# A change to a kernel

A Trainium2 kernel in raw Bass. Each change is traced through the code before it is run; then its result is given, and at the end why.

## The inputs

From the reference program:

~~~python
kernel_name = 'mk_seq_postln_d2_jaxref_r8_5dfd17'
~~~

The reference program's inputs, by name, type and shape:

~~~text
L0_attn_x: float32 [2, 1024, 128]
L0_attn_basis_q: float32 [32, 128]
L0_attn_phase_q: float32 [128, 32]
L0_attn_amp_q: float32 [128, 32]
L0_attn_basis_k: float32 [32, 128]
L0_attn_phase_k: float32 [128, 32]
L0_attn_amp_k: float32 [128, 32]
L0_attn_basis_v: float32 [32, 128]
L0_attn_phase_v: float32 [128, 32]
L0_attn_amp_v: float32 [128, 32]
L0_attn_basis_o: float32 [32, 128]
L0_attn_phase_o: float32 [128, 32]
L0_attn_amp_o: float32 [128, 32]
L0_ffn_router_w: float32 [128, 8]
L0_ffn_w1: float32 [8, 128, 512]
L0_ffn_b1: float32 [8, 512]
L0_ffn_w2: float32 [8, 512, 128]
L0_ffn_b2: float32 [8, 128]
L0_ffn_sw1: float32 [128, 512]
L0_ffn_sb1: float32 [512]
L0_ffn_sw2: float32 [512, 128]
L0_ffn_sb2: float32 [128]
L1_attn_W_in: float32 [128, 512]
L1_attn_conv_w: float32 [256, 1, 4]
L1_attn_conv_b: float32 [256]
L1_attn_W_x: float32 [256, 40]
L1_attn_W_dt: float32 [8, 256]
L1_attn_b_dt: float32 [256]
L1_attn_A_log: float32 [256, 16]
L1_attn_D: float32 [256]
L1_attn_W_out: float32 [256, 128]
L1_ffn_cn_w1: float32 [128, 128]
L1_ffn_cn_b1: float32 [128]
L1_ffn_cn_w2: float32 [128, 64]
L1_ffn_cn_b2: float32 [64]
L1_ffn_cn_w3: float32 [64, 32]
L1_ffn_cn_b3: float32 [32]
L1_ffn_cn_w4: float32 [32, 1]
L1_ffn_cn_b4: float32 [1]
L1_ffn_gc_w1: float32 [128, 64]
L1_ffn_gc_b1: float32 [64]
L1_ffn_gc_w2: float32 [64, 32]
L1_ffn_gc_b2: float32 [32]
L1_ffn_gc_w3: float32 [32, 1]
L1_ffn_gc_b3: float32 [1]
L1_ffn_adaptive_range: float32 [1]
~~~

## The kernel

This version passes the check below. Parts that the changes do not touch are left out, as marked.

~~~python
from contextlib import ExitStack
import concourse.bass as bass
from concourse import mybir
F32 = mybir.dt.float32
BF16 = mybir.dt.bfloat16
I32 = mybir.dt.int32
ALU = mybir.AluOpType
ACT = mybir.ActivationFunctionType
AX = mybir.AxisListType.X
P = 128
B, L, C = 2, 1024, 128
NTOK = B * L
NT = NTOK // P
CH = 512
NCH = NTOK // CH
HEADS, HD, HARM = 16, 8, 32
# ... lines 17 to 29 left out
EXP, FF, CAP = 8, 512, 640
FT, ST = FF // P, CAP // P
SLOTS = EXP * CAP
# ... lines 33 to 35 left out
DIN, ST_N, TAPS, RANK = 256, 16, 4, 8
DT = DIN // P
SCANS = B * DT * ST_N
HRING = 4
# ... lines 40 to 61 left out
def build(nc, a, out):
    ctx = ExitStack()
    with ctx:
        def sb(name, shape, dt=F32):
            return ctx.enter_context(nc.sbuf_tensor(name, shape, dt))
        def sem(name):
            return ctx.enter_context(nc.semaphore(name))
        def dram(name, shape, dt=F32):
            return nc.dram_tensor(name, shape, dt, kind="Internal").ap()
        pair = [ctx.enter_context(nc.psum_tensor(f"pair{i}", [P, 2 * CH], F32)) for i in range(4)]
        bank = [pair[i // 2][:, (i % 2) * CH:(i % 2 + 1) * CH] for i in range(8)]
        ring_bank, pv_bank, st_pair = bank[0:3], bank[3], pair[2:4]
# ... lines 74 to 76 left out
        slot_x_d = dram("slot_x_d", [SLOTS + NTOK, C + 1])
        picked_d = dram("picked_d", [2 * NTOK + SLOTS, C])
        b_rows_d = dram("b_rows_d", [B, ST_N, L])
        brow = sb("brow", [BROWS, P])
        biasT = sb("biasT", [P, BROWS])
        zero = sb("zero", [P, SLOTS // P // 4 * (C + 1)])
# ... lines 83 to 86 left out
        xT = sb("xT", [P, NTOK])
# ... lines 88 to 93 left out
        expand = sb("expand", [P, B * 4, P])
        AR = sb("arena", [P, ARENA])
        used = [0]
        def ar(nfloat):
            at = used[0]
            used[0] += nfloat
            assert used[0] <= ARENA, used[0]
            return AR[:, at:at + nfloat]
        q_split = ar(3 * NTOK // 2).bitcast(BF16).rearrange("p (a n) -> p a n", a=3)
        k_split = ar(3 * NTOK // 2).bitcast(BF16).rearrange("p (a n) -> p a n", a=3)
        resid = ar(NTOK).rearrange("p (c n) -> p c n", c=4)
# ... lines 105 to 118 left out
        used[0] = 0
        o_par = ar(2 * NTOK).rearrange("p (s n) -> p s n", s=2)
        den = ar(2 * L // 4).rearrange("p (s n) -> p s n", s=2)
        onorm = ar(NTOK)
        used[0] = 7 * NTOK
        acc = ar(NTOK).rearrange("p (t c) -> p t c", t=NT)
        picked = ar(2 * NTOK).rearrange("p (w t c) -> p w t c", w=2, t=NT)
        used[0] = 0
# ... lines 127 to 136 left out
        b2all = sb("b2all", [P, EXP, C])
        rw = sb("rw", [P, EXP])
        before = sb("before", [P, P], BF16)
# ... lines 140 to 145 left out
        RW = {n: sb("rw_" + n, [P, 2, EXP, NT]) for n in ("mask", "incl", "pos", "keep", "t")}
        mask_b = sb("mask_b", [P, 2, EXP, NT], BF16)
        rt = sb("rt", [P, 6, NT])
        rt2 = sb("rt2", [P, 6, 2, NT])
        cap1 = sb("cap1", [P, EXP])
        slot_i = sb("slot_i", [P, 2, NT], I32)
        slot_n = sb("slot_n", [P, EXP, ST])
        second = sb("second", [P, EXP, ST])
        vacant = sb("vacant", [P, EXP, ST])
        number = sb("number", [P, 2, ST])
        vrow = sb("vrow", [P, ST])
        back_i = sb("back_i", [P, 2, ST], I32)
        used[0] = 0
        uu = ar(B * DT * L).rearrange("p (g n) -> p g n", g=B * DT)
        delta = ar(B * DT * L).rearrange("p (g n) -> p g n", g=B * DT)
        du = ar(B * DT * L).rearrange("p (g n) -> p g n", g=B * DT)
        gate = ar(B * DT * L).rearrange("p (g n) -> p g n", g=B * DT)
        bc_parts = ar(NTOK // 2).bitcast(BF16)
        low = xT[:, :]
        sp_l = ar(4 * L).rearrange("p (s n) -> p s n", s=4)
        ring0 = used[0]
        hh = ar(HRING * L).rearrange("p (s n) -> p s n", s=HRING)
# ... lines 168 to 178 stand in the diff
        m2 = ar(2 * CH).rearrange("p (g n) -> p g n", g=2)
        m3 = ar(CH)
        tf = ar(NTOK).rearrange("p (c n) -> p c n", c=NCH)
        tw_in = ar(NTOK).rearrange("p (c n) -> p c n", c=NCH)
# ... lines 183 to 189 stand in the diff
        wx3 = sb("wx3", [P, DT, 104])
        wdt = sb("wdt", [P, DIN])
        alog = sb("alog", [P, DT, ST_N])
        wout = sb("wout", [P, DT, C])
        sel = sb("sel", [96, 2 * ST_N, P], BF16)
        cw1, cw2, cw3, cw4 = (sb(f"cw{j + 1}", [P, n]) for j, n in enumerate((P, P // 2, P // 4, 1)))
        cb2, cb3, cb4 = sb("cb2", [P, 1]), sb("cb3", [P, 1]), sb("cb4", [P, 1])
        gw = [sb(f"gw{j}", sh) for j, sh in ((1, [P, 64]), (2, [64, 32]), (3, [32, 1]))]
        gb1, gb2, gb3 = sb("gb1", [64, 1]), sb("gb2", [32, 1]), sb("gb3", [P, 1])
        w4b, gw3b = sb("w4b", [P, P]), sb("gw3b", [32, P])
        rng = sb("rng", [P, 1])
        sgn = sb("sgn", [P, 1])
        gmean = sb("gmean", [P, 2, B])
        g1, g2, gf = sb("g1", [64, B]), sb("g2", [32, B]), sb("gf", [P, B])
        c_in = sb("c_in", [P, 4, B])
        ln_stats = sb("ln_stats", [P, NT, 6])
        lnv = sb("lnv", [P, NT, 2])
        lnb = sb("lnb", [P, NT])
        def one(tile, g):
            return tile[:, bass.ds(g, 1), :].rearrange("p o n -> p (o n)")
        S = {}
        def s_(name):
            if name not in S:
                S[name] = sem(name)
            return S[name]
# ... lines 215 to 227 left out
        def ln_late(dve, v, ch, t0, n, count):
            dve.wait_ge(s_("ln_sqrt"), count)
            ch(v.reciprocal(lnv[:, t0:t0 + n, 1], lnv[:, t0:t0 + n, 1]))
            for t in range(t0, t0 + n):
                v.tensor_scalar(xres[:, t, :], xres[:, t, :], lnv[:, t, 0:1], lnv[:, t, 1:2], ALU.subtract, ALU.mult)\
# ... lines 233 to 236 left out
        def ln_apply(act, sc, gi, count, ready):
            act.wait_ge(s_("ln_scale"), count)
            for t in range(4 * gi, 4 * gi + 4):
                sc.activation(xres[:, t, :], xres[:, t, :], ACT.Identity, bias=lnb[:, t:t + 1], scale=lnv[:, t, 1:2])\
# ... lines 241 to 246 left out
        def _(sp):
# ... lines 248 to 251 left out
            for row, n, src in ((B1_ROW, 32, a["L0_ffn_b1"].rearrange("e (f p) -> (e f) p", p=P)),
# ... lines 253 to 257 left out
                sp.dma_start(brow[row:row + n, :], src).then_inc(s_("brow_loaded"), 16)
# ... lines 259 to 262 left out
            sp.dma_start(b2all[:, :, :], bass.AP(tensor=a["L0_ffn_b2"].tensor, offset=0, ap=[[0, P], [C, EXP], [1, C]]))\
# ... lines 264 to 266 left out
            for dst, src in ((win[:, :], a[m + "W_in"]),
                             (convw[:, :, :], bass.AP(tensor=a[m + "conv_w"].tensor, offset=0, ap=[[TAPS, P], [P * TAPS, DT], [1, TAPS]])),
                             (wx[:, :, :], a[m + "W_x"].rearrange("(t p) c -> p t c", p=P)),
                             (wdt[96:96 + RANK, :], a[m + "W_dt"]),
                             (alog[:, :, :], a[m + "A_log"].rearrange("(t p) c -> p t c", p=P)),
                             (wout[:, :, :], a[m + "W_out"].rearrange("(t p) c -> p t c", p=P))):
                sp.dma_start(dst, src).then_inc(s_("mixer_loaded"), 16)
# ... lines 274 to 277 left out
            for dst, src in [(cw1[:, :], a[f + "cn_w1"]), (cw2[:, :], a[f + "cn_w2"])] + \
# ... lines 279 to 286 left out
                sp.dma_start(dst, src).then_inc(s_("net_loaded"), 16)
# ... lines 288 to 315 left out
            def load_heads(u, n, loaded):
                row, b = (u % HEADS) * HD, u // HEADS
                for par in range(2):
                    src = bass.AP(tensor=head_out_d.tensor, offset=(u * 2 + par) * (HD + 1) * L,
                                  ap=[[2 * (HD + 1) * L, n], [L, HD], [1, L]])
                    sp.dma_start(o_par[row:row + n * HD, par, b * L:(b + 1) * L], src).then_inc(s_(loaded), 16)
            def load_dens(b, loaded):
                for par in range(2):
                    src = bass.AP(tensor=head_out_d.tensor, offset=((b * HEADS * 2 + par) * (HD + 1) + HD) * L,
                                  ap=[[L // 4, 4], [2 * (HD + 1) * L, HEADS], [1, L // 4]])
                    sp.dma_start(den[64 * b:64 * b + 64, par, :], src).then_inc(s_(loaded), 16)
# ... lines 327 to 381 left out
                                                      ap=[[C + 1, P], [P * (C + 1), ST], [1, C + 1]]))\
                    .then_inc(s_(f"slots_loaded{s}"), 16)
            sp.wait_ge(s_("onorm_ready"), 4)
            for e in range(2):
                load_weights(e, e)
            sp.wait_ge(s_("scattered"), 2 * NT * 16)
            for e in range(2):
                load_slots(e, e)
            def expert_io(i, s):
                e = 2 * i + s
                sp.wait_ge(s_("xeT_done"), e + 1)
                sp.wait_ge(s_("number_kept"), e + 1)
                load_slots(e + 2, s)
                sp.wait_ge(s_("ye_ready"), e + 2)
                load_weights(e + 2, s)
            with sp.Fori(0, EXP // 2 - 1) as i:
                for s in range(2):
                    expert_io(i, s)
            for s in range(2):
                sp.wait_ge(s_(f"ye_stored{s}"), EXP // 2 * ST * 16)
            for gi in range(4):
                for w in range(2):
# ... lines 404 to 419 stand in the diff
                    sp.dma_start(tw_in[dst:dst + 64, 2 * h:2 * h + 2, :].rearrange("p c n -> p (c n)"),
                                 xT[src:src + 64, h * L:(h + 1) * L]).then_inc(s_(f"loaded{h}"), 16)
            for i in range(CYCLES):
                for h in range(B):
                    twist(i, h)
            for gi in range(4):
                if gi < 3:
                    sp.wait_ge(s_("early_ready"), 36 + 4 * gi + 4)
                else:
                    sp.wait_ge(s_("late_ready"), 16)
                sp.dma_start(out[gi // 2, (gi % 2) * CH:(gi % 2 + 1) * CH, :].rearrange("(t p) c -> p t c", p=P),
                             xres[:, 4 * gi:4 * gi + 4, :]).then_inc(s_("out_stored"), 16)
            sp.wait_ge(s_("out_stored"), 4 * 16)
        @block.gpsimd
        def _(pool):
            g = nc.gpsimd
            ch = Chain(pool, s_("pool_chain"))
            ch(g.memset(ident[:], 0.0))
            g.affine_select(out=ident[:], in_=ident[:], compare_op=ALU.not_equal, fill=1.0, base=0,
                            pattern=[[-1, P]], channel_multiplier=1).then_inc(s_("ident_ready"), 1)
            ch(g.iota(xnum[:, :, C:C + 1].rearrange("p t o -> p (t o)"), pattern=[[P, NT]], base=1, channel_multiplier=1,
                      allow_small_or_imprecise_dtypes=True))
# ... lines 442 to 453 left out
            def stage_v(u, s):
                src = vtok[:, :, :, :, :].rearrange("p b h k d -> p (b h) k d")
                return g.tensor_copy(vst[:, s, :, 0:HD], src[:, bass.ds(u, 1), :, :].rearrange("p o k d -> p (o k) d"))
# ... lines 457 to 490 left out
            ch.mark(g.memset(zero[:], 0.0))
# ... lines 492 to 503 left out
            ch.mark(g.iota(vacant[:], pattern=[[CAP, EXP], [P, ST]], base=NTOK + 1, channel_multiplier=1,
# ... lines 505 to 513 left out
            def clear_sel(q):
                ch(g.affine_select(out=sel[:], in_=sel[:], compare_op=ALU.not_equal, fill=1.0, base=-32 * q,
                                   pattern=[[-1, 2 * ST_N], [0, P]], channel_multiplier=1))
            def make_expand():
                flat = expand[:, :, :].rearrange("p q m -> p (q m)")
                ch(g.memset(expand[:], 1.0))
# ... lines 520 to 568 left out
                pool.wait_ge(s_("ye_ready"), 2 * i + s + 2)
                pool.sem_inc(s_("pool_waited"), 1)
                for k in range(ST):
                    scatter_y(s, k)
                if reused:
                    pool.wait_ge(s_(f"ye_stored{s}"), ST * 16 * (i + 1))
                    pool.sem_inc(s_("ye_left"), 1)
            with pool.Fori(0, EXP // 2 - 1) as i:
                for s in range(2):
                    scatter_expert(i, s)
            scatter_expert(EXP // 2 - 1, 0, False)
            pool.wait_ge(s_("back_ready"), EXP + 1)
            for k in range(ST):
                pool.wait_ge(s_("ye_ready"), EXP + 1 + k)
                scatter_y(1, k)
            for gi in range(2, 4):
                pool.wait_ge(s_("first_scaled"), gi - 1)
                ag = acc[:, 4 * gi:4 * gi + 4, :]
                g.tensor_tensor(ag, ag, picked[:, 0, 4 * gi:4 * gi + 4, :], ALU.add).then_inc(s_("first_added"), 1)
            pool.wait_ge(s_("mixer_loaded"), 6 * 16)
            for k in range(3):
                ch.mark(g.tensor_copy(wx3[:, :, 32 * k:32 * k + 32], wx[:, :, RANK:RANK + 2 * ST_N]))
# ... lines 591 to 610 stand in the diff
                if q > 0 and n == 0:
                    pool.wait_ge(s_("later_terms"), 2 * q)
                pool.wait_ge(s_(f"b_spread{k % HRING}"), 16 * (k // HRING + 1))
                if k >= HRING:
# ... lines 615 to 625 stand in the diff
            sc = nc.scalar
            ch = Chain(act, s_("act_chain"))
            def load_x(b):
                act.dma_start(xres[:, b * 8:b * 8 + 8, :],
                              a["L0_attn_x"][b].rearrange("(t p) c -> p t c", p=P)).then_inc(s_(f"x_loaded{b}"), 16)
            load_x(0)
            for j, n in enumerate("qkvo"):
                act.dma_start(basis[32 * j:32 * j + 32, :], a[f"L0_attn_basis_{n}"]).then_inc(s_("basis_loaded"), 16)
            load_x(1)
            act.wait_ge(s_("args_ready"), 1)
            sc.activation(wtmp[:, 1, :], wtmp[:, 0, :], ACT.Sin).then_inc(s_("sin_done"), 1)
            for c in (0, 2):
                act.wait_ge(s_("xT_done"), c + 1)
                sc.copy(xT[:, c * CH:(c + 1) * CH], bank[c][:, :]).then_inc(s_("xT_copied_a"), 1)
            def part1(n):
                split, w, c = split_chunk(n)
                act.wait_ge(s_("qk_done"), n + 1)
                sc.copy(split[:, 0, c * CH:(c + 1) * CH], bank[4 * w + c][:, :]).then_inc(s_("part1_done"), 1)
            def part2(n):
                split, w, c = split_chunk(n)
                act.wait_ge(s_("resid_done"), n + 1)
                sc.copy(split[:, 1, c * CH:(c + 1) * CH], resid[:, n % 4, :]).then_inc(s_("part2_done"), 1)
# ... lines 648 to 652 left out
            for c in range(NCH):
                act.wait_ge(s_("v_done"), c + 1)
                b, t0 = c // 2, 4 * (c % 2)
                sc.copy(vtok[:, b, :, t0:t0 + 4, :].rearrange("p h k d -> p k h d"),
                        bank[c][:, :].rearrange("p (k h d) -> p k h d", k=4, h=HEADS)).then_inc(s_("v_copied"), 1)
            act.wait_ge(s_("constants_ready"), 1)
            for k in range(4):
                act.dma_start(slot_x_d[k * (SLOTS // 4):(k + 1) * (SLOTS // 4), :].rearrange("(p r) c -> p (r c)", p=P),
                             zero[:, :]).then_inc(s_("rows_zeroed"), 16)
            for k in range(4):
                act.dma_start(picked_d[k * (NTOK // 2):(k + 1) * (NTOK // 2), :].rearrange("(p r) c -> p (r c)", p=P),
                             zero[:, 0:NTOK // 2 // P * C]).then_inc(s_("rows_zeroed"), 16)
            def exps(G, kt, w):
                act.wait_ge(s_("st_done"), G + 2)
                act.wait_ge(s_("probs_free"), G + 1)
                sc.activation(probs[:, kt % NPROB, :], st_pair[kt % 2][:, :], ACT.Exp, scale=SCALE)\
# ... lines 669 to 672 left out
            def unit(i, s, last):
# ... lines 674 to 680 left out
                sc.copy(pvs[:, s % 2, :], pv_bank).then_inc(s_("pv_copied"), 1)
# ... lines 682 to 692 left out
            for b in range(B):
# ... lines 694 to 698 left out
                for c in (2 * b, 2 * b + 1):
                    act.wait_ge(s_("xT_done"), 1 * NCH + c + 1)
                    sc.copy(xT[:, c * CH:(c + 1) * CH], bank[c][:, :]).then_inc(s_("x_turned"), 1)
# ... lines 702 to 704 left out
            for c in range(NCH):
                if c >= 2:
                    act.wait_ge(s_("shared_done"), c - 1)
                for f in range(FT):
                    act.wait_ge(s_("shared_up"), c * FT + f + 1)
                    sc.activation(hsT[:, c % 2, f, :], bank[f][:, :], ACT.Silu, bias=biasT[:, SB1_ROW + f:SB1_ROW + f + 1])\
                        .then_inc(s_("shared_act"), 1)
            def expert_act(i, s):
                e = 2 * i + s
                act.wait_ge(s_("ye_done"), e + 1)
                for f in range(FT):
                    act.wait_ge(s_("up_done"), FT * e + f + 1)
                    sc.activation(hT[:, f, :].rearrange("p (h n) -> p h n", h=2),
                                  pair[1 + f % 2][:, :].rearrange("p (h n) -> p h n", h=2)[:, :, 0:CAP // 2],
                                  ACT.Silu, bias=biasT[:, bass.ds(FT * e + f, 1)]).then_inc(s_("up_act"), 1)
# ... lines 720 to 724 left out
            for gi in range(2, 4):
                if gi == 3:
                    ln_root(act, sc, 0, 5)
                act.wait_ge(s_(f"picked{gi}"), 2 * 16)
                for tt in range(4 * gi, 4 * gi + 4):
                    ins = sc.activation(picked[:, 0, tt, :], picked[:, 0, tt, :], ACT.Identity, scale=rt2[:, 4, 0, tt:tt + 1])
                ins.then_inc(s_("first_scaled"), 1)
            def copy_x2T(c):
                act.wait_ge(s_("xT_done"), 2 * NCH + c + 1)
                sc.copy(xT[:, c * CH:(c + 1) * CH], bank[c][:, :]).then_inc(s_("x_turned"), 1)
            for gi in range(1, 4):
                ln_root(act, sc, gi, 4 + gi + 1)
                if gi >= 2:
                    copy_x2T(gi - 2)
                ln_apply(act, sc, gi - 1, 3 + gi, "early_ready")
            def last_tap(q):
                d = q % DT
                act.wait_ge(s_("u_in_done"), q + 1)
                sc.activation(uu[:, q, :], pair[U_PAIR[q]][:, :], ACT.Identity, bias=biasT[:, CONVB_ROW + d:CONVB_ROW + d + 1],
                              scale=convw[:, d, TAPS - 1:TAPS]).then_inc(s_("last_tap"), 1)
            def silu_gate(q):
                act.wait_ge(s_("gate_done"), q + 1)
                sc.activation(gate[:, q, :], pair[GATE_PAIR[q]][:, :], ACT.Silu).then_inc(s_("gate_ready"), 1)
# ... lines 748 to 769 stand in the diff
            silu_gate(0)
            last_tap(1)
            silu_u(0)
            silu_gate(1)
            last_tap(2)
            silu_gate(2)
# ... lines 776 to 781 stand in the diff
            bc_part2(0)
# ... lines 783 to 805 stand in the diff
                if q > 0 and n == 0:
                    act.wait_ge(s_("later_terms"), 2 * q - 1)
                if k >= 2:
# ... lines 809 to 814 stand in the diff
            for gi in range(4):
                ln_root(act, sc, gi, 8 + gi + 1)
                if gi >= 2:
                    copy_x3T(gi - 2)
                if gi > 0:
                    ln_apply(act, sc, gi - 1, 6 + gi, "early_ready")
            copy_x3T(2)
            copy_x3T(3)
            act.wait_ge(s_("net_loaded"), NET_LOADS * 16)
            def global_act(n, dst, src, function, bias, scale=1.0):
                act.wait_ge(s_("global_mm"), n + 1)
                sc.activation(dst, src, function, bias=bias, scale=scale).then_inc(s_("global_act"), 1)
            def gelu1(i, h, k):
                act.wait_ge(s_(f"net_mm{h}"), NET_STEPS * i + k + 1)
                sc.activation(m1[:, 2 * h + k, :], bank[2 * h + k][:, :], ACT.Gelu, bias=biasT[:, CNB1_ROW:CNB1_ROW + 1])\
                    .then_inc(s_(f"net_act{h}"), 1)
            def gelu2(i, h):
                act.wait_ge(s_(f"net_mm{h}"), NET_STEPS * i + 3)
                sc.activation(m2[:, h, :], bank[4 + h][:, :], ACT.Gelu, bias=cb2[:, :]).then_inc(s_(f"net_act{h}"), 1)
            def gelu3(i, h):
                rows = slice(64 * h, 64 * h + 64)
                act.wait_ge(s_(f"net_mm{h}"), NET_STEPS * i + 4)
                sc.activation(m3[rows, :], bank[6][rows, :], ACT.Gelu, bias=cb3[rows, :]).then_inc(s_(f"net_act{h}"), 1)
            def tanh(i, h):
                for k in range(2):
                    act.wait_ge(s_(f"net_mm{h}"), NET_STEPS * i + 4 + k + 1)
                    act.wait_ge(s_("state_ready"), NCH * i + 2 * h + 2)
                    sc.activation(tf[:, 2 * h + k, :], bank[2 * h + k][:, :], ACT.Tanh, bias=cb4[:, :], scale=0.5)\
# ... lines 843 to 869 left out
        def _(dve):
# ... lines 871 to 876 left out
            ch(v.tensor_scalar(wtmp[:, 1, :], wtmp[:, 0, :], ROUND, None, ALU.subtract))
# ... lines 878 to 898 left out
            def residue(n):
# ... lines 900 to 903 left out
                v.tensor_tensor(resid[:, n % 4, :], bank[4 * w + c][:, :], split[:, 0, c * CH:(c + 1) * CH],
                                ALU.subtract).then_inc(s_("resid_done"), 1)
            def part3(n):
# ... lines 907 to 909 left out
                v.tensor_tensor(split[:, 2, c * CH:(c + 1) * CH], resid[:, n % 4, :],
                                split[:, 1, c * CH:(c + 1) * CH], ALU.subtract).then_inc(s_("split_done"), 1)
# ... lines 912 to 933 left out
            def normalise(b, dens, spread_banks):
                rows, sl = slice(64 * b, 64 * b + 64), slice(b * L, (b + 1) * L)
# ... lines 936 to 939 left out
                ch(v.tensor_tensor(o_par[:, 0, sl], o_par[:, 0, sl], o_par[:, 1, sl], ALU.add))
# ... lines 941 to 979 left out
            v.tensor_tensor(ls, lg, over_e(rt[:, 0, :]), ALU.subtract).then_inc(s_("logits_shifted"), 1)
# ... lines 981 to 985 left out
            def place(w):
# ... lines 987 to 991 left out
                ch(v.tensor_tensor(tw[:, w], incl[:, w], et2(totals), ALU.subtract))
# ... lines 993 to 1017 left out
            ch(v.tensor_scalar(second[:, :, :], second[:, :, :], float(NTOK), -1.0, ALU.mult, ALU.add))
# ... lines 1019 to 1033 left out
            def copy_xeT(e, s, i, first):
                dve.wait_ge(s_("xeT_done"), e + 1)
                v.tensor_copy(xeT[:, s, :], pair[0][:, 0:CAP]).then_inc(s_("xeT_ready"), 1)
# ... lines 1037 to 1041 left out
            def expert_out(e, s, i, last=False):
# ... lines 1043 to 1051 left out
                if last:
                    for k in range(ST):
                        dve.wait_ge(s_("ye_done"), e + 2 + k)
                        v.tensor_tensor(yer[:, s, k, :], bank[2 + k][:, 0:C], b2all[:, e, :], ALU.add).then_inc(s_("ye_ready"), 1)
                    return
                dve.wait_ge(s_("ye_done"), e + 2)
                v.tensor_tensor(yer[:, s, :, :], pair[3][:, 0:CAP].rearrange("p (t c) -> p t c", t=ST),
                                b2all[:, bass.ds(e, 1), :].to_broadcast([P, ST, C]), ALU.add).then_inc(s_("ye_ready"), 1)
# ... lines 1060 to 1073 left out
                dve.wait_ge(s_(f"picked{gi}"), 2 * 16)
                if gi > 1:
                    dve.wait_ge(s_("first_added"), gi - 1)
                for w in range(1 if gi > 1 else 0, 2):
                    for t in range(4 * gi, 4 * gi + 4):
                        dst = acc if w == 0 else xres
                        ch.mark(v.scalar_tensor_tensor(dst[:, t, :], picked[:, w, t, :], rt2[:, 4, w, t:t + 1], acc[:, t, :],
                                                       ALU.mult, ALU.add))
                    ch.wait()
                ln_start(dve, v, ch, 4 * gi, 4)
                if gi > 0:
                    ln_end(dve, v, ch, 4 * gi - 4, 4, 4 + gi)
            ln_late(dve, v, ch, 12, 4, 8)
            dve.wait_ge(s_("mixer_loaded"), 6 * 16)
            v.tensor_scalar(alog[:, :, :], alog[:, :, :], LOG_RATE_MAX, None, ALU.min).then_inc(s_("rate_step"), 1)
            def other_taps(q):
                dve.wait_ge(s_("last_tap"), q + 1)
                for j in range(1, TAPS):
                    ins = v.scalar_tensor_tensor(uu[:, q, j:L], pair[U_PAIR[q]][:, 0:L - j],
                                                 convw[:, q % DT, TAPS - 1 - j:TAPS - j], uu[:, q, j:L], ALU.mult, ALU.add)
                    if j < TAPS - 1:
                        ch(ins)
# ... lines 1096 to 1117 stand in the diff
                v.tensor_scalar(delta[:, q, :], pair[DELTA_PAIR[q]][:, :], bias, 0.0, ALU.add, ALU.max)\
                    .then_inc(s_("sp_relu"), 1)
            for q in range(B * DT):
                other_taps(q)
# ... lines 1122 to 1144 stand in the diff
                if k >= HRING:
                    dve.wait_ge(s_("y_added"), k - HRING + 1)
                v.tensor_tensor_scan(hh[:, k % HRING, :], dA_pair[k % 2][:, :], dBu[:, k % HRING, :], 0.0, ALU.mult, ALU.add)\
                    .then_inc(s_("h_ready"), 1)
            def weigh(k):
                dve.wait_ge(s_("h_ready"), k + 1)
                dve.wait_ge(s_("c_ready"), k + 1)
                v.tensor_tensor(hh[:, k % HRING, :], hh[:, k % HRING, :], c_pair[:, :], ALU.mult)\
                    .then_inc(s_("hc_ready"), 1)
            def finish_y(q):
                d = q % DT
                dve.wait_ge(s_("y_added"), ST_N * (q + 1))
                v.scalar_tensor_tensor(uu[:, q, :], uu[:, q, :], biasT[:, D_ROW + d:D_ROW + d + 1], y_pair[:, :],
                                       ALU.mult, ALU.add).then_inc(s_("y_read"), 1)
                dve.wait_ge(s_("y_read"), q + 1)
# ... lines 1160 to 1168 stand in the diff
            dve.wait_ge(s_("net_loaded"), NET_LOADS * 16)
            ch.mark(v.tensor_copy(gw3b[:, :], gw[2][:, 0:1].to_broadcast([32, P])))
            ch.mark(v.tensor_copy(w4b[:, :], cw4[:, 0:1].to_broadcast([P, P])))
            ch(v.tensor_scalar(cb4[:, :], cb4[:, :], 0.5, None, ALU.mult))
            ch(v.tensor_scalar(gb3[:, :], gb3[:, :], 0.5, None, ALU.mult))
            for gi in range(4):
                dve.wait_ge(s_("mixer_out"), gi + 1)
                xg = xres[:, 4 * gi:4 * gi + 4, :]
                ch(v.tensor_tensor(xg, xg, bank[gi][:, :].rearrange("p (t c) -> p t c", t=4), ALU.add))
                ln_start(dve, v, ch, 4 * gi, 4)
                if gi > 0:
                    ln_end(dve, v, ch, 4 * gi - 4, 4, 8 + gi)
            ln_late(dve, v, ch, 12, 4, 12)
            for b in range(B):
                dve.wait_ge(s_("state_ready"), 2 * b + 2)
                ch(v.tensor_reduce(gmean[:, 0, b:b + 1], xT[:, b * L:(b + 1) * L], AX, ALU.add))
            v.tensor_scalar(gmean[:, 1, :], gmean[:, 0, :], 1.0 / L, None, ALU.mult).then_inc(s_("mean_ready"), 1)
            ch(v.tensor_scalar(c_in[:, 3, 0:1], rng[:, :], sgn[:, :], 0.3, ALU.mult, ALU.mult))
            dve.wait_ge(s_("global_act"), 3)
            ch(v.tensor_scalar(c_in[:, 0, :], gf[:, :], 0.7, None, ALU.mult))
            ch(v.tensor_scalar(c_in[:, 1, :], c_in[:, 0, :], rng[:, :], 0.1, ALU.mult, ALU.add))
            ch(v.tensor_scalar(c_in[:, 2, :], c_in[:, 1, :], sgn[:, :], None, ALU.mult))
# ... lines 1191 to 1226 left out
        def _(pe):
# ... lines 1228 to 1304 left out
            def spread_recip(b, banks):
                pe.wait_ge(s_("recip_ready"), b + 1)
                pe.wait_ge(s_("constants_ready"), 2)
                for h in range(2):
                    for k in range(2):
                        last = t.matmul(banks[h][:, k * (L // 4):(k + 1) * (L // 4)],
                                        expand[64 * b:64 * b + 64, 4 * b + 2 * h + k, :], den[64 * b:64 * b + 64, 1, :],
# ... lines 1312 to 1426 left out
            def slots_T(s, count):
                pe.wait_ge(s_(f"slots_loaded{s}"), count)
                for k in range(ST):
                    last = t.transpose(pair[0][:, k * P:(k + 1) * P], xer[:, s, k, 0:C], ident[:])
                last.then_inc(s_("xeT_done"), 1)
            def expert(i, s, last_e):
# ... lines 1433 to 1435 left out
                for f in range(FT):
                    pe.wait_ge(s_("up_act"), FT * e + f + 2)
                    for h in range(2):
                        last = t.matmul(pair[1 + f % 2][:, h * CH:h * CH + CAP // 2], w1r[:, s, f * P:(f + 1) * P],
# ... lines 1440 to 1445 left out
                for k in range(ST):
                    dst = bank[2 + k][:, 0:C] if last_e else pair[3][:, k * C:(k + 1) * C]
# ... lines 1448 to 1480 left out
            def tokens(q, h):
                at = (q // DT) * L + h * CH
                return slice(at, at + CH)
            def u_in(q):
                for h in range(2):
                    last = t.matmul(pair[U_PAIR[q]][:, h * CH:(h + 1) * CH], win[:, (q % DT) * P:(q % DT + 1) * P],
                                    xT[:, tokens(q, h)], start=True, stop=True)
                last.then_inc(s_("u_in_done"), 1)
            def gate_in(q):
                for h in range(2):
                    last = t.matmul(pair[GATE_PAIR[q]][:, h * CH:(h + 1) * CH],
                                    win[:, DIN + (q % DT) * P:DIN + (q % DT + 1) * P], xT[:, tokens(q, h)],
                                    start=True, stop=True)
                last.then_inc(s_("gate_done"), 1)
            def bc(b):
                pe.wait_ge(s_("u_ready"), DT * b + DT)
                for h in range(2):
                    for d in range(DT):
                        last = t.matmul(pair[BC_PAIR[b]][0:104, h * CH:(h + 1) * CH], wx3[:, d, :],
                                        uu[:, DT * b + d, h * CH:(h + 1) * CH], start=d == 0, stop=d == DT - 1)
                last.then_inc(s_("bc_done"), 1)
            def delta_in(q):
                pe.wait_ge(s_("low_ready"), q // DT + 1)
                for h in range(2):
                    last = t.matmul(pair[DELTA_PAIR[q]][:, h * CH:(h + 1) * CH],
                                    wdt[96:96 + RANK, (q % DT) * P:(q % DT + 1) * P], low[96:96 + RANK, tokens(q, h)],
                                    start=True, stop=True)
                last.then_inc(s_("delta_done"), 1)
            u_in(0)
            x2_T(2)
            x2_T(3)
            gate_in(0)
            pe.wait_ge(s_("x_turned"), NCH + 4)
            u_in(1)
            gate_in(1)
            pe.wait_ge(s_("taps_done"), 1)
            u_in(2)
            pe.wait_ge(s_("gate_ready"), 1)
            gate_in(2)
            pe.wait_ge(s_("gate_ready"), 2)
            u_in(3)
            pe.wait_ge(s_("wx3_ready"), 1)
            pe.wait_ge(s_("taps_done"), 2)
            bc(0)
            pe.wait_ge(s_("gate_ready"), 3)
# ... lines 1526 to 1543 stand in the diff
                ins.then_inc(s_("c_ready"), 1)
            def add_y(k):
                n = k % ST_N
                if n == 0 and k > 0:
                    pe.wait_ge(s_("y_read"), k // ST_N)
                for h in range(2):
# ... lines 1550 to 1560 stand in the diff
                pe.wait_ge(s_("h_ready"), SCANS)
                pe.wait_ge(s_("hc_ready"), SCANS)
                for k in range(4):
                    at = (c % 2) * CH + k * P
                    for d in range(DT):
                        last = t.matmul(bank[c][:, k * P:(k + 1) * P], gate[:, DT * (c // 2) + d, at:at + P], wout[:, d, :],
                                        start=d == 0, stop=d == DT - 1)
                last.then_inc(s_("mixer_out"), 1)
            for c in range(NCH):
                if c < 3:
                    pe.wait_ge(s_("early_ready"), 24 + 4 * c + 4)
                else:
                    pe.wait_ge(s_("late_ready"), 12)
                for k in range(4):
                    last = t.transpose(bank[c][:, k * P:(k + 1) * P], xres[:, 4 * c + k, :], ident[:])
                last.then_inc(s_("xT_done"), 1)
                stay_awake((8, 8, 2, 0)[c], bank[7])
            pe.wait_ge(s_("net_loaded"), NET_LOADS * 16)
            def global_layer(n, w, src, dst):
                if n:
                    pe.wait_ge(s_("global_act"), n)
                else:
                    pe.wait_ge(s_("mean_ready"), 1)
                t.matmul(dst, w, src, start=True, stop=True).then_inc(s_("global_mm"), 1)
# ... lines 1585 to 1653 left out
~~~

## The check

Each version is built for the chip and then run in the instruction-level simulator with its race detector on. The run must end, and the outputs must be finite and agree with the reference within bounds. A version can fail by a data race, a semaphore race, a deadlock, NaN or inf, wrong values, a read of memory that it has not written, or a refusal by the build. The simulator fills memory that was never written with NaN and refuses most reads of bytes that still belong to an earlier tile. The race detector takes semaphore waits and drains, with what follows from them, as order. Queue order serves between TensorE's matmuls and transposes, except in the row-tile case below; on another engine it does not order a compute instruction's write after an earlier compute instruction's read, whatever the distance. It also counts as data races, when nothing orders them, two engines on one PSUM bank and 32-partition quadrant, reads included; two matmuls from different row tiles of one tiling mode into one bank and quadrant; and two Pool instructions in which different Q7 cores both read or both write the same 16 partitions, the cores being counted from each operand's start partition. A wait on an engine's compute instruction covers its earlier compute instructions. Most reads of SBUF or PSUM bytes last written under another tensor's name are refused, padding included.

## Change 1, to the kernel above

~~~diff
--- before.py
+++ after.py
@@ -168,11 +168,12 @@
         dBu = ar(HRING * L).rearrange("p (s n) -> p s n", s=HRING)
         Bs = ar(HRING * L).rearrange("p (s n) -> p s n", s=HRING)
         used[0] = ring0
-        sp_w = ar(4 * L).rearrange("p (s n) -> p s n", s=4)
-        bc_r = ar(NTOK)
-        bc_p2 = ar(NTOK // 2).bitcast(BF16)
-        used[0] = ring0 + 2 * HRING * L
+        sp_w0 = ar(L)
+        used[0] = ring0 + (2 * HRING + 2) * L
         b_rows = ar(NTOK)
+        sp_w = b2all[:, :, :].rearrange("p e c -> p (e c)")
+        bc_r = (sp_w, expand[:, :, :].rearrange("p e c -> p (e c)"))
+        bc_p2 = zero[:, 0:L].bitcast(BF16)
         dA_pair, c_pair, y_pair = (pair[0], pair[2]), pair[1], pair[3]
         used[0] = 0
         m1 = ar(NTOK).rearrange("p (c n) -> p c n", c=NCH)
@@ -183,7 +184,7 @@
         tw_s = ar(NTOK).rearrange("p (c n) -> p c n", c=NCH)
         base = ar(NTOK).rearrange("p (c n) -> p c n", c=NCH)
         prod = ar(NTOK).rearrange("p (c n) -> p c n", c=NCH)
-        U_PAIR, GATE_PAIR, DELTA_PAIR, BC_PAIR = (0, 1, 0, 3), (2, 3, 2, 2), (0, 3, 2, 0), (1, 1)
+        U_PAIR, GATE_PAIR, DELTA_PAIR, BC_PAIR = (0, 1, 0, 3), (2, 3, 2, 2), (0, 3, 3, 3), (1, 1)
         win = sb("win", [P, 2 * DIN])
         convw = sb("convw", [P, DT, TAPS])
         wx = sb("wx", [P, DT, RANK + 2 * ST_N])
@@ -404,16 +405,23 @@
                     sp.dma_start(picked[:, w, 4 * gi:4 * gi + 4, :],
                                  picked_d[w * NTOK + gi * CH:w * NTOK + (gi + 1) * CH, :].rearrange("(t p) c -> p t c", p=P))\
                         .then_inc(s_(f"picked{gi}"), 16)
-            for b in range(B):
-                sp.wait_ge(s_("bc_1"), 2 * b + 1)
+            def store_b(b):
+                sp.wait_ge(s_("b_ready"), b + 1)
                 sp.dma_start(b_rows_d[b], b_rows[0:ST_N, b * L:(b + 1) * L]).then_inc(s_("b_rows_stored"), 16)
-            sp.wait_ge(s_("b_rows_stored"), B * 16)
-            for k in range(SCANS):
+            def spread_b(k):
                 if k >= HRING:
                     sp.wait_ge(s_("dBu_ready"), k - HRING + 1)
                 b, n = k // (DT * ST_N), k % ST_N
                 sp.dma_start(Bs[:, k % HRING, :], bass.AP(tensor=b_rows_d.tensor, offset=(b * ST_N + n) * L, ap=[[0, P], [1, L]]))\
                     .then_inc(s_(f"b_spread{k % HRING}"), 16)
+            store_b(0)
+            sp.wait_ge(s_("b_rows_stored"), 16)
+            for k in range(3):
+                spread_b(k)
+            store_b(1)
+            sp.wait_ge(s_("b_rows_stored"), 2 * 16)
+            for k in range(3, SCANS):
+                spread_b(k)
             def twist(i, h):
                 sp.wait_ge(s_("state_ready"), NCH * i + 2 * h + 2)
                 for dst, src in ((0, 64), (64, 0)):
@@ -591,20 +599,21 @@
             g.tensor_copy(wx3[:, :, 96:104], wx[:, :, 0:RANK]).then_inc(s_("wx3_ready"), 1)
             ch.wait()
             pool.wait_ge(s_("wx3_ready"), 1)
+            def rounding(q):
+                pool.wait_ge(s_("sp_c"), q + 1)
+                g.tensor_tensor(du[:, q, :], sp_w, du[:, q, :], ALU.add).then_inc(s_("sp_small"), 1)
             def small_term(q):
                 pool.wait_ge(s_("sp_ln"), q + 1)
-                pool.wait_ge(s_("sp_c"), q + 1)
-                g.tensor_tensor(sp_l[:, q, :], sp_l[:, q, :], du[:, q, :], ALU.subtract).then_inc(s_("sp_small"), 1)
-            small_term(0)
-            pool.wait_ge(s_("bc_ready"), B)
+                pool.wait_ge(s_("sp_small"), 2 * q)
+                g.tensor_tensor(sp_l[:, q, :], sp_l[:, q, :], du[:, q, :], ALU.add).then_inc(s_("sp_small"), 1)
             def finish_delta(q):
-                pool.wait_ge(s_("sp_small"), q + 1)
+                pool.wait_ge(s_("sp_small"), 2 * q + 1)
+                pool.wait_ge(s_("sp_relu"), q + 1)
                 g.tensor_tensor(delta[:, q, :], delta[:, q, :], sp_l[:, q, :], ALU.add).then_inc(s_("later_terms"), 1)
             def finish_du(q):
                 pool.wait_ge(s_("later_terms"), 2 * q - 1)
                 g.tensor_tensor(du[:, q, :], delta[:, q, :], uu[:, q, :], ALU.mult).then_inc(s_("later_terms"), 1)
             pool.wait_ge(s_("first_terms"), 2)
-            pool.wait_ge(s_("sp_relu"), B * DT)
             pool.wait_ge(s_("u_ready"), B * DT)
             for k in range(SCANS):
                 q, n = k // ST_N, k % ST_N
@@ -615,11 +624,13 @@
                     pool.wait_ge(s_("h_ready"), k - HRING + 1)
                 g.tensor_tensor(dBu[:, k % HRING, :], du[:, q, :], Bs[:, k % HRING, :], ALU.mult)\
                     .then_inc(s_("dBu_ready"), 1)
-                if q + 1 < B * DT and n == 3:
+                if q + 1 < B * DT and n == 8:
+                    rounding(q + 1)
+                if q + 1 < B * DT and n == 10:
                     small_term(q + 1)
-                if q + 1 < B * DT and n == 5:
+                if q + 1 < B * DT and n == 12:
                     finish_delta(q + 1)
-                if q + 1 < B * DT and n == 8:
+                if q + 1 < B * DT and n == 14:
                     finish_du(q + 1)
         @block.scalar
         def _(act):
@@ -748,22 +759,36 @@
             def silu_u(q):
                 act.wait_ge(s_("taps_done"), q + 1)
                 sc.activation(uu[:, q, :], uu[:, q, :], ACT.Silu).then_inc(s_("u_ready"), 1)
+            def bc_low(b):
+                act.wait_ge(s_("bc_done"), b + 1)
+                sc.copy(low[96:96 + RANK, b * L:(b + 1) * L], pair[BC_PAIR[b]][96:96 + RANK, :]).then_inc(s_("low_ready"), 1)
+            def bc_rows(b):
+                sc.copy(b_rows[0:ST_N, b * L:(b + 1) * L], pair[BC_PAIR[b]][0:ST_N, :]).then_inc(s_("b_ready"), 1)
             def bc_part1(b):
-                act.wait_ge(s_("bc_done"), b + 1)
-                sl, src = slice(b * L, (b + 1) * L), pair[BC_PAIR[b]]
-                sc.copy(low[96:96 + RANK, sl], src[96:96 + RANK, :]).then_inc(s_("low_ready"), 1)
-                sc.copy(b_rows[0:ST_N, sl], src[0:ST_N, :]).then_inc(s_("bc_1"), 1)
-                sc.copy(bc_parts[0:96, sl], src[0:96, :]).then_inc(s_("bc_1"), 1)
+                sc.copy(bc_parts[0:96, b * L:(b + 1) * L], pair[BC_PAIR[b]][0:96, :]).then_inc(s_("bc_1"), 1)
             def bc_part2(b):
                 act.wait_ge(s_("bc_rest"), b + 1)
-                sl = slice(b * L, (b + 1) * L)
-                sc.copy(bc_p2[0:96, sl], bc_r[0:96, sl]).then_inc(s_("bc_2"), 1)
-            def exp_abs(q):
+                sc.copy(bc_p2[0:96, b * L:(b + 1) * L], bc_r[b][0:96, :]).then_inc(s_("bc_2"), 1)
+            def absolute(q):
                 act.wait_ge(s_("delta_done"), q + 1)
                 bias = biasT[:, BDT_ROW + q % 2:BDT_ROW + q % 2 + 1]
                 sc.activation(sp_l[:, q, :], pair[DELTA_PAIR[q]][:, :], ACT.Abs, bias=bias).then_inc(s_("sp_abs"), 1)
+            def exp_abs(q):
                 act.wait_ge(s_("sp_abs"), q + 1)
                 sc.activation(du[:, q, :], sp_l[:, q, :], ACT.Exp, scale=-1.0).then_inc(s_("sp_exp"), 1)
+            def plus_one(q):
+                if q > 1:
+                    act.wait_ge(s_("sp_small"), 2 * q - 2)
+                act.wait_ge(s_("bc_ready"), 1)
+                act.wait_ge(s_("sp_exp"), q + 1)
+                sc.activation(sp_w, du[:, q, :], ACT.Identity, bias=1.0).then_inc(s_("sp_w_ready"), 1)
+            def log_w(q, w):
+                act.wait_ge(s_("sp_exp"), q + 1)
+                act.wait_ge(s_("sp_w_ready"), q + 1)
+                sc.activation(sp_l[:, q, :], w, ACT.Ln).then_inc(s_("sp_ln"), 1)
+            def one_minus(q):
+                act.wait_ge(s_("sp_ln"), q + 1)
+                sc.activation(sp_w, sp_w, ACT.Identity, bias=1.0, scale=-1.0).then_inc(s_("sp_c"), 1)
             last_tap(0)
             copy_x2T(2)
             copy_x2T(3)
@@ -776,6 +801,8 @@
             silu_u(1)
             last_tap(3)
             silu_u(2)
+            bc_low(0)
+            bc_rows(0)
             bc_part1(0)
             silu_gate(3)
             silu_u(3)
@@ -783,23 +810,14 @@
             sc.preload_act_table_set("natural_log_exp_and_others")
             act.wait_ge(s_("rate_step"), 1)
             sc.activation(alog[:, :, :], alog[:, :, :], ACT.Exp).then_inc(s_("rate_step"), 1)
-            def log_w(q):
-                act.wait_ge(s_("sp_exp"), q + 1)
-                act.wait_ge(s_("sp_w_ready"), q + 1)
-                sc.activation(sp_l[:, q, :], sp_w[:, q, :], ACT.Ln).then_inc(s_("sp_ln"), 1)
+            absolute(0)
             exp_abs(0)
+            log_w(0, sp_w0)
+            absolute(1)
+            bc_low(1)
             bc_part1(1)
-            log_w(0)
-            exp_abs(1)
-            exp_abs(2)
-            bc_part2(1)
-            log_w(1)
-            exp_abs(3)
-            log_w(2)
-            log_w(3)
             act.wait_ge(s_("rate_step"), 3)
-            act.wait_ge(s_("sp_relu"), B * DT)
-            for k in range(SCANS):
+            def decay(k):
                 q, n = k // ST_N, k % ST_N
                 if q == 0 and n == 0:
                     act.wait_ge(s_("first_terms"), 1)
@@ -809,6 +827,25 @@
                     act.wait_ge(s_("h_ready"), k - 1)
                 sc.activation(dA_pair[k % 2][:, :], delta[:, q, :], ACT.Exp, scale=alog[:, q % DT, n:n + 1])\
                     .then_inc(s_("dA_ready"), 1)
+            decay(0)
+            bc_rows(1)
+            decay(1)
+            absolute(2)
+            decay(2)
+            absolute(3)
+            for k in range(3, SCANS):
+                decay(k)
+                q, n = k // ST_N, k % ST_N
+                if q + 1 < B * DT and n == 3:
+                    exp_abs(q + 1)
+                if q + 1 < B * DT and n == 4:
+                    plus_one(q + 1)
+                if q + 1 < B * DT and n == 5:
+                    log_w(q + 1, sp_w)
+                if q + 1 < B * DT and n == 6:
+                    one_minus(q + 1)
+                if k == 8:
+                    bc_part2(1)
             def copy_x3T(c):
                 act.wait_ge(s_("xT_done"), 3 * NCH + c + 1)
                 sc.copy(xT[:, c * CH:(c + 1) * CH], bank[c][:, :]).then_inc(s_("state_ready"), 1)
@@ -1096,22 +1133,16 @@
                 ins.then_inc(s_("taps_done"), 1)
             def bc_rest(b):
                 sl = slice(b * L, (b + 1) * L)
-                dve.wait_ge(s_("bc_1"), 2 * b + 2)
-                v.tensor_tensor(bc_r[0:96, sl], pair[BC_PAIR[b]][0:96, :], bc_parts[0:96, sl], ALU.subtract)\
+                dve.wait_ge(s_("bc_1"), b + 1)
+                v.tensor_tensor(bc_r[b][0:96, :], pair[BC_PAIR[b]][0:96, :], bc_parts[0:96, sl], ALU.subtract)\
                     .then_inc(s_("bc_rest"), 1)
             def bc_split(b):
                 sl = slice(b * L, (b + 1) * L)
                 dve.wait_ge(s_("bc_2"), b + 1)
                 dve.wait_ge(s_("bc_rest"), b + 1)
                 ch(v.tensor_copy(bc_parts[32:64, sl], bc_p2[32:64, sl]))
-                v.tensor_tensor(bc_parts[64:96, sl], bc_r[64:96, sl], bc_p2[64:96, sl], ALU.subtract)\
+                v.tensor_tensor(bc_parts[64:96, sl], bc_r[b][64:96, :], bc_p2[64:96, sl], ALU.subtract)\
                     .then_inc(s_("bc_ready"), 1)
-            def log_terms(q):
-                dve.wait_ge(s_("sp_exp"), q + 1)
-                v.tensor_scalar(sp_w[:, q, :], du[:, q, :], 1.0, None, ALU.add).then_inc(s_("sp_w_ready"), 1)
-                dve.wait_ge(s_("sp_w_ready"), q + 1)
-                v.scalar_tensor_tensor(du[:, q, :], sp_w[:, q, :], -1.0, du[:, q, :], ALU.add, ALU.subtract)\
-                    .then_inc(s_("sp_c"), 1)
             def relu(q):
                 bias = biasT[:, BDT_ROW + q % 2:BDT_ROW + q % 2 + 1]
                 dve.wait_ge(s_("sp_abs"), q + 1)
@@ -1122,23 +1153,23 @@
             bc_rest(0)
             bc_split(0)
             relu(0)
-            log_terms(0)
+            dve.wait_ge(s_("sp_exp"), 1)
+            v.tensor_scalar(sp_w0, du[:, 0, :], 1.0, None, ALU.add).then_inc(s_("sp_w_ready"), 1)
+            dve.wait_ge(s_("sp_w_ready"), 1)
+            v.scalar_tensor_tensor(du[:, 0, :], sp_w0, -1.0, du[:, 0, :], ALU.add, ALU.subtract).then_inc(s_("sp_c"), 1)
             dve.wait_ge(s_("rate_step"), 2)
             v.tensor_scalar(alog[:, :, :], alog[:, :, :], -1.0, None, ALU.mult).then_inc(s_("rate_step"), 1)
-            bc_rest(1)
-            relu(1)
-            log_terms(1)
-            relu(2)
-            log_terms(2)
-            relu(3)
-            bc_split(1)
+            dve.wait_ge(s_("sp_ln"), 1)
+            dve.wait_ge(s_("sp_c"), 1)
+            v.tensor_tensor(sp_l[:, 0, :], sp_l[:, 0, :], du[:, 0, :], ALU.subtract).then_inc(s_("sp_small"), 1)
+            dve.wait_ge(s_("sp_small"), 1)
             dve.wait_ge(s_("sp_relu"), 1)
-            dve.wait_ge(s_("sp_small"), 1)
             v.tensor_tensor(delta[:, 0, :], delta[:, 0, :], sp_l[:, 0, :], ALU.add).then_inc(s_("first_terms"), 1)
             dve.wait_ge(s_("first_terms"), 1)
+            dve.wait_ge(s_("u_ready"), 1)
             v.tensor_tensor(du[:, 0, :], delta[:, 0, :], uu[:, 0, :], ALU.mult).then_inc(s_("first_terms"), 1)
-            log_terms(3)
-            dve.wait_ge(s_("sp_ln"), B * DT)
+            relu(1)
+            bc_rest(1)
             def scan(k):
                 dve.wait_ge(s_("dA_ready"), k + 1)
                 dve.wait_ge(s_("dBu_ready"), k + 1)
@@ -1160,9 +1191,15 @@
                 v.tensor_tensor(gate[:, q, :], gate[:, q, :], uu[:, q, :], ALU.mult).then_inc(s_("y_ready"), 1)
             scan(0)
             for k in range(SCANS):
+                if k == 0:
+                    relu(2)
                 if k + 1 < SCANS:
                     scan(k + 1)
+                if k == 1:
+                    relu(3)
                 weigh(k)
+                if k == 20:
+                    bc_split(1)
                 if k >= ST_N and k % ST_N == 1:
                     finish_y(k // ST_N - 1)
             finish_y(B * DT - 1)
@@ -1526,18 +1563,17 @@
             gate_in(3)
             pe.wait_ge(s_("taps_done"), 3)
             delta_in(0)
+            pe.wait_ge(s_("taps_done"), 4)
+            delta_in(1)
+            pe.wait_ge(s_("b_ready"), 1)
             pe.wait_ge(s_("bc_rest"), 1)
             bc(1)
-            pe.wait_ge(s_("taps_done"), 4)
-            delta_in(1)
-            pe.wait_ge(s_("gate_ready"), 4)
+            pe.wait_ge(s_("sp_relu"), 2)
             delta_in(2)
-            pe.wait_ge(s_("sp_relu"), 1)
-            delta_in(3)
-            pe.wait_ge(s_("bc_ready"), B)
-            pe.wait_ge(s_("sp_relu"), B * DT)
             def spread_c(k):
                 at = k // (DT * ST_N) * L
+                if k % (DT * ST_N) == 0:
+                    pe.wait_ge(s_("bc_ready"), k // (DT * ST_N) + 1)
                 for h in range(2):
                     ins = t.matmul(c_pair[:, h * CH:(h + 1) * CH], sel[:, ST_N + k % ST_N, :],
                                    bc_parts[0:96, at + h * CH:at + (h + 1) * CH], start=True, stop=True)
@@ -1550,11 +1586,17 @@
                     ins = t.matmul(y_pair[:, h * CH:(h + 1) * CH], ident[:], hh[:, k % HRING, h * CH:(h + 1) * CH],
                                    start=n == 0, stop=n == ST_N - 1)
                 ins.then_inc(s_("y_added"), 1)
+            pe.wait_ge(s_("bc_rest"), 2)
+            pe.wait_ge(s_("b_ready"), 2)
             spread_c(0)
+            pe.wait_ge(s_("sp_relu"), 3)
+            delta_in(3)
             for k in range(SCANS):
                 pe.wait_ge(s_("hc_ready"), k + 1)
                 if k + 1 < SCANS:
                     spread_c(k + 1)
+                if k == 0:
+                    pe.wait_ge(s_("sp_relu"), B * DT)
                 add_y(k)
             for c in range(NCH):
                 pe.wait_ge(s_("y_ready"), DT * (c // 2) + DT)
~~~

### Trace

1. Hunks in order.
- Arena: `sp_w0` takes `ring0..ring0+L` (hh slot 0). `b_rows` moves to `ring0+10L..12L`, which is Bs slots 2 and 3. `sp_w` aliases `b2all`, `bc_r` is (`b2all`, `expand`), `bc_p2` aliases `zero` as bf16.
- `DELTA_PAIR` becomes (0,3,3,3).
- SP: `store_b(0)`, spreads 0..2, `store_b(1)`, spreads 3..63; new semaphore `b_ready`.
- Pool: new `rounding`; `small_term` adds; `sp_small` counts change; the `bc_ready` and `sp_relu>=4` waits are removed; new positions n=8,10,12,14.
- ACT: `bc_low`, `bc_rows`, `absolute`, `plus_one`, `one_minus`; new order interleaved with `decay`; `sp_relu>=4` removed.
- DVE: `log_terms` inlined for q=0; `relu(2)`, `relu(3)`, `bc_split(1)` move into the scan loop; `sp_ln>=4` removed.
- PE: `delta_in` reordered; `spread_c` waits `bc_ready`; `sp_relu>=4` before `add_y(0)`.

2. Shapes. L=1024. `b2all` is 8×128=1024 floats, `expand` is 8×128=1024. `zero` has 5120/128/4×129=1290 floats; `zero[:, 0:1024]` as bf16 gives 2048 elements, enough for `b*L:(b+1)*L`. The views keep the names `b2all`, `expand`, `zero`, and each read part (rows 0:96, or all rows after `plus_one`) is written first. Pool operands are SBUF only. Arena use does not grow.

3. b_rows against Bs. hh is ring0..4L, dBu 4L..8L, Bs 8L..12L. b_rows batch 0 is 10L..11L (Bs slot 2), batch 1 is 11L..12L (Bs slot 3). Does a spread overwrite unstored rows? `spread_b(2)` follows `sp.wait_ge(s_("b_rows_stored"), 16)`, so batch 0 has left. `spread_b(3)` follows the wait for 32. The 16 wait precedes `store_b(1)`, so only one DMA is in flight on that semaphore. ACT's `bc_rows(1)` writes slot 3 before `store_b(1)` through `b_ready>=2`. No overlap in time remains.

4. dA writes into pair[0] and pair[2]. `decay(0)` waits `first_terms>=1`, which DVE raises after `relu(0)` read pair[0] and after `sp_ln>=1`, an ACT instruction later than `absolute(0)`. `decay(1)` writes pair[2], last read by `silu_gate(3)` on ACT; the same `sp_ln` chain covers it. Both banks are free when written.

5. pair[3] sequence. `delta_in(1)` waits `taps_done>=4` (U_PAIR[3]=3 read finished). `delta_in(2)` waits `sp_relu>=2`; `relu(1)` waited `sp_abs>=2`, so both readers are done. `delta_in(3)` waits `sp_relu>=3`, `add_y(0)` waits `sp_relu>=4`. ACT's `absolute(q)` and DVE's `relu(q)` are separated by `sp_abs`. The chain is complete.

6. pair[1]. `bc(1)` waits `b_ready>=1` and `bc_rest>=1`. DVE `bc_rest(0)` waits `bc_1>=1`, and `bc_part1(0)` is after `bc_low(0)` and `bc_rows(0)` on ACT, so that wait covers all three ACT reads. For batch 1 the order differs. ACT issues `bc_low(1)`, `bc_part1(1)`, `decay(0)`, then `bc_rows(1)`:
`sc.copy(b_rows[0:ST_N, ...], pair[BC_PAIR[b]][0:ST_N, :])` reads pair[1], partitions 0..15, both banks.
DVE `bc_rest(1)` reads `pair[1][0:96, :]` after `dve.wait_ge(s_("bc_1"), 2)`, which covers only up to `bc_part1(1)`. Both touch quadrant 0 of both banks.

7. Is either read ordered before the other? Forward: does ACT, before `bc_rows(1)`, wait on anything after `bc_rest(1)`? Its waits are `rate_step>=3`, `first_terms>=1` in `decay(0)` (k=0, so no `h_ready` wait), and `bc_rows` has no wait of its own. DVE's order is: first `first_terms` increment, second increment, `relu(1)`, `bc_rest(1)`. `first_terms>=1` and `rate_step` 3 both come from DVE instructions earlier than `bc_rest(1)`. Backward: does DVE, before `bc_rest(1)`, wait on anything after `bc_rows(1)`? Its waits are `sp_exp>=1`, `sp_ln>=1`, `u_ready>=1`, `sp_abs>=2` (`absolute(1)`) and `bc_1>=2`; all are ACT instructions earlier than `bc_rows(1)`. `b_ready` is waited on by SP and PE only. The Trainium skill, PSUM — Partial Sum Buffer, states that a ScalarE read and a VectorE read of one bank and quadrant collide, and the check counts this as a data race. In the old code `bc_1>=2b+2` covered all three copies; the new count `b+1` does not for b=1. This is an unordered pair.

8. Timing of that pair. After `first_terms` 1, ACT runs `decay(0)` (one 1024-wide activation), then `bc_rows(1)`. DVE runs the du multiply, `relu(1)`, then `bc_rest(1)`. The two are close in time, and the detector goes by ordering in any case.

9. Deadlock, early region. ACT `bc_low(1)` needs `bc(1)`, which needs `b_ready` 1 and `bc_rest` 1, both earlier. `absolute(2)` needs `delta_in(2)`, which needs `relu(1)`, available. DVE: `scan(0)`, `relu(2)` needs `absolute(2)`, which follows `decay(1)` without an `h_ready` wait. `decay(2)` needs `h_ready>=1`. `absolute(3)` needs `delta_in(3)`: `bc_rest` 2, `b_ready` 2, `sp_relu` 3, all reachable. DVE continues `scan(1)`, `weigh(0)`, `scan(2)`, `relu(3)`. `weigh(1)` needs `spread_c(1)`, issued before PE's `sp_relu>=4` wait. `scan(4)` needs `y_added>=1`, after `relu(3)`. `spread_c(32)` needs `bc_split(1)` at k=20, which needs `bc_part2(1)` at k=8. No cycle.

10. Counts. `sp_small`: DVE gives 1, `rounding(q)` gives 2q, `small_term(q)` gives 2q+1; waits 2q and 2q+1 match. `plus_one(2)` waits 2, so `rounding(1)` has read `sp_w`. `sp_c`: DVE 1, `one_minus(q)` gives q+1. `sp_w_ready` follows the same pattern. The DVE increments precede the ACT and Pool ones through `first_terms`.

11. Values. q≥1: w=1+e, sp_l=ln w, sp_w=1−w, du=(1−w)+e, sp_l+=du. The old form subtracted (w−1)−e; the two are equal. `one_minus` waits `sp_ln`, so `log_w` has read `sp_w`. `plus_one(1)` overwrites `bc_r[0]` after `bc_ready>=1`; ACT's own `bc_part2(0)` read is covered through `bc_2`.

12. Other places. `scan(0)` writes hh slot 0 over `sp_w0`: DVE waited `sp_ln>=1` and `sp_c>=1`, covering both readers. `bc_part2(1)` writes a disjoint half of `bc_p2`. Pool's `finish_du` write after its `rounding` and `small_term` accesses is chained by `sp_small` and `later_terms`. The DVE write to `b2all` is separated from the `expert_out` reads before it by many chained DVE waits; the last readers of `zero` and `expand` lie partly in lines left out.

13. Forecast. No build refusal or deadlock appears. The read of pair[1] by `bc_rows(1)` on ScalarE and by `bc_rest(1)` on VectorE share banks and quadrant 0 with no ordering on any path, so the run should stop on a PSUM bank conflict, reported as a data race.

Verdict before the run: it fails with a data race (chance of passing: 5 in 100).

### Result

The version failed with a data race.

~~~text
PsumBankConflict: PSUM bank conflict (core 0): DVE READ(pair1) and the earlier Activation READ(pair1) both use PSUM bank 2, partitions 0-31, and nothing orders them: the earlier instruction is Activation instruction #450 and engine DVE is only synchronized with Activation instructions through #448.
Prior Instruction I-2289 : ACT TensorCopy out=[dt.float32@arena_set+32768:[[33792, 16], [1, 1024]]] in=[dt.float32@pair1_set:[[1024, 16], [1, 1024]]]  update:S[b_ready]++1
Current Instruction I-4375 : DVE TensorTensor wait:S[bc_1]>=2 out=[dt.float32@expand_set:[[1024, 96], [1, 1024]]] in=[dt.float32@pair1_set:[[1024, 96], [1, 1024]], dt.bfloat16@arena_set+33792:[[67584, 96], [1, 1024]]] op=AluOpType.subtract  update:S[bc_rest]++1
~~~

## Trying a fix

Steps 6 and 7 found it. ACT I-2289, instruction #450, is `bc_rows(1)`; DVE I-4375 is `bc_rest(1)`, whose `bc_1>=2` reaches only #448, `bc_part1(1)`. Bank 2 is the first half of `pair[1]`. `bc_rest` must also wait for `b_ready`, which keeps the changed order.

~~~diff
--- before.py
+++ after.py
@@ -1135,4 +1135,5 @@
                 sl = slice(b * L, (b + 1) * L)
                 dve.wait_ge(s_("bc_1"), b + 1)
+                dve.wait_ge(s_("b_ready"), b + 1)
                 v.tensor_tensor(bc_r[b][0:96, :], pair[BC_PAIR[b]][0:96, :], bc_parts[0:96, sl], ALU.subtract)\
                     .then_inc(s_("bc_rest"), 1)
~~~

`b_ready` 2 is raised by `bc_rows(1)` itself, so the DVE read then follows the ACT read in both banks. No deadlock arises: before `bc_rows(1)`, `decay(0)` needs only `first_terms` 1, which DVE raises before `bc_rest(1)`. For batch 0 the count is already due before `bc_1` 1. No space or other count changes. The remaining risk is a second fault in the reused `zero`, `expand` or `b2all`, whose earlier uses lie partly in left-out lines. Chance of passing: 85 in 100.

The patched version passed the check.

The run confirms that the added wait on `b_ready` clears the reported conflict and that no other fault stops the check; the patched version was not run on a chip. It cures the fault. `bc_rest(1)` and the VectorE instructions behind it, `scan(0)` first, now start only after `bc_rows(1)`, so their overlap with it is given up, as is that of `bc_rest(1)` with `decay(0)`. Issuing `bc_rows(1)` before `bc_part1(1)`, as for batch 0, is another place to mend, untested.

## Why change 1 failed

The rule that decides the case is that two engines may not access one PSUM bank and quadrant at once, reads included; the check states it, and so does the Trainium skill, PSUM — Partial Sum Buffer.

Before the change, the copy into `b_rows` stood inside `bc_part1`, ahead of the `bc_parts` copy, and `bc_rest` waited for `2 * b + 2`, which covered it.

A chip would be harmed whenever the reads overlap: that page reports status 1004 and wrong read data. Whether they overlap on a chip: not run.

The trace in hindsight. Steps 6 and 7 decided it: they named the pair and tested both directions. Step 7's list of VectorE waits is not complete: it omits `rate_step>=2`, `bc_2>=1` and `sp_c>=1`, among others; all come from earlier instructions. Its list of ScalarE waits is not complete either: it omits `bc_done>=2` and `delta_done>=2`, among others, and the TensorE instructions behind those wait for nothing at or after `bc_rest(1)`. So the finding holds. Step 12 left open the last readers of `zero` and `expand`, which lie partly in left-out lines; the patched version keeps those aliases and passes, which settles the doubt for the check. The trace named no second fault, and the run showed none.

To carry over. When one of several ScalarE reads of a PSUM tile is split off and moved later in the queue, check for each batch that every access by another engine to that bank and quadrant is ordered against the moved read, directly or through other engines. Either that access follows a wait for a compute instruction or an explicit drain at or after the moved read, or the moved read follows a wait for a compute instruction or an explicit drain at or after that access.
